# A change to a kernel

A Trainium2 kernel in raw Bass. Each change is traced through the code before it is run; then its result is given, and at the end why.

## The inputs

From the reference program:

~~~python
kernel_name = 'mk_seq_preln_d2_jaxref_r8_9fd5c4'
~~~

The reference program's inputs, by name, type and shape:

~~~text
L0_attn_hidden_states: float32 [1, 1024, 256]
L0_attn_w_qkv: float32 [256, 8192]
L0_attn_w_z: float32 [256, 4096]
L0_attn_w_b: float32 [256, 32]
L0_attn_w_a: float32 [256, 32]
L0_attn_conv_w: float32 [8192, 4]
L0_attn_dt_bias: float32 [32]
L0_attn_A_log: float32 [32]
L0_attn_norm_gamma: float32 [128]
L0_attn_w_out: float32 [4096, 256]
L0_ffn_W1: float32 [512, 256]
L0_ffn_b1: float32 [512]
L0_ffn_W2: float32 [512, 512]
L0_ffn_b2: float32 [512]
L0_ffn_W3: float32 [256, 512]
L0_ffn_b3: float32 [256]
L1_attn_Wq: float32 [256, 256]
L1_attn_bq: float32 [256]
L1_attn_Wk: float32 [256, 256]
L1_attn_bk: float32 [256]
L1_attn_Wv: float32 [256, 256]
L1_attn_bv: float32 [256]
L1_attn_Wo: float32 [256, 256]
L1_attn_bo: float32 [256]
L1_ffn_w_norm: float32 [256]
L1_ffn_w_router: float32 [256, 32]
L1_ffn_w_gate: float32 [32, 256, 176]
L1_ffn_w_up: float32 [32, 256, 176]
L1_ffn_w_down: float32 [32, 176, 256]
L1_ffn_sw_gate: float32 [256, 704]
L1_ffn_sw_up: float32 [256, 704]
L1_ffn_sw_down: float32 [704, 256]
L1_ffn_w_shared_gate: float32 [256, 1]
~~~

## The kernel

This version passes the check below. Parts that the changes do not touch are left out, as marked.

~~~python
from contextlib import ExitStack
import concourse.bass as bass
from concourse import mybir
ALU = mybir.AluOpType
ACT = mybir.ActivationFunctionType
AX_X = mybir.AxisListType.X
F32 = mybir.dt.float32
U32 = mybir.dt.uint32
P = 128
T = 1024
D = 256
KD = D // P
# ... lines 13 to 15 left out
class Alloc:
    psum_banks = None
    def __init__(self, nc, stack, stage, outer=None):
        self.nc, self.stack, self.stage, self.outer = nc, stack, stage, outer
        self.next_bank = 0
        self.sems = []
    def sb(self, name, shape, dtype=F32):
        return self.stack.enter_context(self.nc.sbuf_tensor(f"{self.stage}_{name}", shape, dtype))
    def psum(self, shape):
        first = self.next_bank
        self.next_bank += -(-int(shape[1] * (shape[2] if len(shape) > 2 else 1)) // 512)
        ap = self.psum_banks[:, first:self.next_bank].rearrange("p a b -> p (a b)")
        return ap.rearrange("p (a b) -> p a b", b=shape[2]) if len(shape) > 2 else ap
    def sem(self, name, stage=None):
        stage = stage or self.stage
        if self.outer:
            return self.outer.sem(name, stage)
        self.sems.append(self.stack.enter_context(self.nc.semaphore(f"{stage}_{name}")))
        return self.sems[-1]
    def clear_sems(self):
        with self.nc.Block() as block:
            @block.gpsimd
            def _(pool):
                for s in self.sems:
                    pool.sem_clear(s)
def bc_mid(ap, n):
    p, m = ap.shape
    return ap.unsqueeze(1).to_broadcast([p, n, m])
def bc_last(ap, n):
    p, m = ap.shape
    return ap.unsqueeze(2).to_broadcast([p, m, n])
def layernorm_transposed(nc, a, x, hT, ident, eps, prefetch=None, rms_weight=None, weight_ready=None, xn=None):
# ... lines 48 to 61 left out
    with nc.Block() as block:
# ... lines 63 to 67 left out
        def _(dve):
# ... lines 69 to 94 left out
            for u in range(4):
                dve.wait_ge(s_flip, u + 1)
                kd, half = u // 2, u % 2
                out = hT[:, kd, half * 512:(half + 1) * 512]
                src = flip[u][:].rearrange("p a b -> p (a b)")
                dve.tensor_copy(out, src).then_inc(s_ht, 1)
# ... lines 101 to 111 left out
        def _(pe):
            for u in range(4):
                kd, half = u // 2, u % 2
# ... lines 115 to 119 left out
HK = 16
HD = 2
C = NT
IT = C * HD
# ... lines 124 to 126 left out
G_, NGAM, GAM, TAIL, GAMC, BETA = range(6)
NQ = 6
STEPS = range(HK + 2)
INVERT = range(0, HK)
# ... lines 131 to 133 left out
class Uses:
    def __init__(self, sem, names, steps, before=0):
        self.sem, self.names = sem, names if callable(names) else (lambda h: names)
# ... lines 137 to 141 left out
    def base(self, h):
        return self.start[h]
    def done(self, h, name):
        return self.start[h] + list(self.names(h)).index(name) + 1
    def end(self, h):
        return self.start[h + 1]
    def ahead(self, h, name):
        return self.done(h, name) - 1
QUANTA = [(c, part) for c in range(C) for part in range(3) if (c, part) != (0, 0)]
NQUANTA = len(QUANTA)
PLAN = [
    [("z0", 0)],
    [("p0", None)],
    [("k0", 1), ("p1", None)],
# ... lines 156 to 164 stand in the diff
    [("p5", None), ("flip0", 0)],
    [("norm_k", 1), ("u6a", 3), ("u6b", 0)],
    [("attn0", 1), ("flip1", 2), ("y7_0", 0)],
    [("z3", 1)],
# ... lines 169 to 176 left out
BANK = {name: b for row in PLAN for name, b in row}
# ... lines 178 to 193 left out
def gated_delta(nc, x, hT, consts, d):
    with ExitStack() as stack:
        a = Alloc(nc, stack, "gdn")
        with ExitStack() as inner:
            layernorm_transposed(nc, Alloc(nc, inner, "norm1", a), x, hT, consts["ident"], EPS_LN)
        coef = a.sb("coef", [P, NQ, HK, IT])
        conv_w = a.sb("conv_w", [P, HK, 4, 4])
        gamma = a.sb("gamma", [P, 1])
        powers = a.sb("powers", [P, 2 * C])
# ... lines 203 to 211 stand in the diff
        a = Alloc(nc, stack, "gate", outer)
        w_ba = a.sb("w_ba", [P, KD, 64])
        dt_b = a.sb("dt_b", [P, 32])
        a_log = a.sb("a_log", [P, 32])
# ... lines 216 to 222 left out
        sp = a.sb("sp", [P, C, 32])
        g = a.sb("g", [P, C, 32])
        tot = a.sb("tot", [P, HK * IT])
        diff = a.sb("diff", [P, HK * IT])
        acc = a.psum([P, C, 64])
        cum = a.psum([P, 512])
        total = a.psum([P, 512])
# ... lines 230 to 235 stand in the diff
        s_in = [a.sem(f"in{i}") for i in range(5)]
        s_mm, s_v, s_a, s_cum = a.sem("mm"), a.sem("vector_step"), a.sem("scalar_step"), a.sem("cum")
        def by_head(ap):
            return ap.rearrange("p c (h e) -> p h c e", e=HD)
        def q(k):
            return coef[:, k].rearrange("p h i -> p (h i)")
        def q4(k):
            return coef[:, k].rearrange("p h (c e) -> p h c e", e=HD)
        with nc.Block() as block:
            @block.sync
            def _(sp_):
                sp_.dma_start(w_ba[:], d["w_ba"]).then_inc(s_in[0], 16)
                sp_.dma_start(dt_b[:], d["dt_bias"].to_broadcast([P, 32])).then_inc(s_in[1], 16)
                sp_.dma_start(a_log[:], d["A_log"].to_broadcast([P, 32])).then_inc(s_in[2], 16)
                sp_.dma_start(conv_w[:], d["conv_w"]).then_inc(s_in[3], 16)
                sp_.dma_start(gamma[:], d["gamma"]).then_inc(s_in[4], 16)
                sp_.wait_ge(s_bt, 1)
                sp_.dma_start(beta_dram.rearrange("(half p) t -> p half t", p=P), beta_t[:]).then_inc(s_bstore, 16)
                sp_.wait_ge(s_bstore, 16)
                by_block = beta_dram.rearrange("(h e c) (b i) -> e (c b) h i", e=HD, c=C, i=BLK)
                for e in range(HD):
# ... lines 257 to 265 stand in the diff
                pool.memset(powers[:, C:2 * C], -0.5)
                pool.memset(minus_half[:], -0.5)
            @block.tensor
            def _(pe):
                pe.wait_ge(s_in[0], 16)
                for c in range(C):
                    for kd in range(KD):
                        ins = pe.matmul(acc[:, c], hT[:, kd, c * P:(c + 1) * P], w_ba[:, kd],
# ... lines 274 to 276 left out
                rows = beta_by_e[:].rearrange("p h e c -> p (h e c)")
                for half in range(2):
                    ins = pe.transpose(turned[:, half], rows[:, half * P:(half + 1) * P], consts["ident"][:])
                ins.then_inc(s_turned, 1)
# ... lines 281 to 286 stand in the diff
                act.activation(neg_rate[:], a_log[:], ACT.Exp).then_inc(s_a, 1)
                act.wait_ge(s_v, 2)
                act.activation(e_b[:], ba[:, :, 0:32], ACT.Exp, scale=-1.0).then_inc(s_a, 1)
                act.wait_ge(s_v, 4)
                act.activation(l1[:], ay[:], ACT.Exp, scale=-1.0).then_inc(s_a, 1)
                act.wait_ge(s_v, 7)
                act.activation(ay[:], l1[:], ACT.Ln).then_inc(s_a, 1)
                act.wait_ge(s_v, 11)
                act.wait_ge(s_cum, 2)
                act.activation(q(GAM), diff[:], ACT.Exp).then_inc(s_a, 1)
                act.activation(q(GAMC), tot[:], ACT.Exp).then_inc(s_a, 1)
                act.wait_ge(s_v, 13)
                act.activation(q(TAIL), tot[:], ACT.Exp).then_inc(s_a, 1)
            @block.vector
            def _(dve):
                dve.memset(ones[:], 1.0).then_inc(s_v, 1)
                dve.wait_ge(s_mm, 1)
                dve.tensor_copy(ba[:], acc[:]).then_inc(s_v, 1)
                dve.wait_ge(s_in[1], 16)
                dve.wait_ge(s_v, 2)
                dve.tensor_tensor(y[:], ba[:, :, 32:64], bc_mid(dt_b[:], C), ALU.add).then_inc(s_v, 1)
                dve.wait_ge(s_v, 3)
                dve.scalar_tensor_tensor(ay[:], y[:], -1.0, y[:], ALU.mult, ALU.max).then_inc(s_v, 1)
                dve.wait_ge(s_a, 2)
                dve.tensor_scalar(e_b[:], e_b[:], 1.0, None, ALU.add).then_inc(s_v, 1)
                dve.wait_ge(s_v, 5)
                dve.reciprocal(q4(BETA), by_head(e_b[:])).then_inc(s_v, 1)
                dve.wait_ge(s_v, 6)
                dve.tensor_copy(beta_by_e[:], q4(BETA).rearrange("p h c e -> p h e c")).then_inc(s_beta, 1)
                dve.wait_ge(s_a, 3)
                dve.tensor_scalar(l1[:], l1[:], 1.0, None, ALU.add).then_inc(s_v, 1)
                dve.wait_ge(s_a, 4)
                dve.scalar_tensor_tensor(sp[:], y[:], 0.0, ay[:], ALU.max, ALU.add).then_inc(s_v, 1)
                dve.wait_ge(s_v, 8)
                dve.scalar_tensor_tensor(g[:], sp[:], -1.0, bc_mid(neg_rate[:], C), ALU.mult, ALU.mult).then_inc(s_v, 1)
                dve.wait_ge(s_v, 9)
                dve.tensor_copy(q4(G_), by_head(g[:])).then_inc(s_v, 1)
                dve.wait_ge(s_turned, 1)
                dve.tensor_copy(beta_t[:], turned[:, 0:2]).then_inc(s_bt, 1)
# ... lines 326 to 338 stand in the diff
    y = [a.sb(f"y{j}", [P, T]) for j in range(4)]
    kT = [a.sb(f"kT{i}", [P, T]) for i in range(3)]
    qT = [a.sb(f"qT{i}", [P, T]) for i in range(2)]
    k_tok = [a.sb(f"k_tok{i}", [P, C, P]) for i in range(2)]
    v_s = [a.sb(f"v_s{i}", [P, IT, P]) for i in range(2)]
    k_norm, q_norm = a.sb("k_norm", [P, C]), a.sb("q_norm", [P, C])
    k_root = a.sb("k_root", [P, C])
# ... lines 346 to 352 stand in the diff
    XT = a.sb("XT", [P, BLK // 2, BLK])
    tmp = a.sb("tmp", [P, BLK // 2, BLK])
    own_row = a.sb("own_row", [P, BLK // 2, BLK])
    nd = a.sb("nd", [P, BLK])
    rnd = a.sb("rnd", [P, BLK])
    cb = a.sb("cb", [P, BLK])
    Xh = a.sb("Xh", [P, IT, HALF])
    Y6, Y7 = tmp, Xh
    Uf = [a.sb(f"Uf{i}", [P, IT, P]) for i in range(2)]
    At = [a.sb(f"At{i}", [P, IT, P]) for i in range(2)]
    kd = nc.dram_tensor("kk_blocks", (C, NB, BLK, BLK), F32, kind="Internal").ap()
# ... lines 364 to 377 left out
    bank = [a.psum([P, 4, P]) for i in range(4)]
# ... lines 379 to 383 left out
    def per_head(sem, *names, before=0, steps=INVERT):
        return Uses(a.sem(sem), names, steps, before)
    full = [Uses(a.sem(f"bank{b}_full"), lambda h, b=b: bank_plan(h, b), STEPS) for b in range(4)]
    free = [Uses(a.sem(f"bank{b}_free"), lambda h, b=b: bank_plan(h, b), STEPS) for b in range(4)]
# ... lines 388 to 392 left out
    og_ready = per_head("og_ready", *[f"og{c}" for c in range(C)], steps=SCAN)
    sq_ready = per_head("squares_summed", *[f"sq{c}{e}" for c in range(C) for e in range(HD)], steps=SCAN)
    pair_full = per_head("pair_full", "0", "1", "2", "3", before=4, steps=AHEAD)
    pair_base = per_head("pair_base_written", "0", "1", "2", "3", before=4, steps=AHEAD)
    conv_done = per_head("conv_tap_done", *[f"{j}{t}" for j in range(4) for t in range(3)], before=12, steps=AHEAD)
    w_in_ready = per_head("w_in_loaded", "w", before=1, steps=AHEAD)
    w_z_ready = per_head("w_z_loaded", "w", steps=SCAN)
    w_o_ready = per_head("w_o_loaded", "w", steps=FINISH)
    k_ready = per_head("keys_ready", "k", "sk", before=2, steps=AHEAD)
# ... lines 402 to 408 stand in the diff
    cb_step = per_head("block_scale_step", "nd", "rnd", "cb")
    solve_step = per_head("solve_step", "scale", "init", *[f"{o}{j}" for j in range(BLK - 1) for o in "ma"])
    xd_stored = per_head("inverse_blocks_stored", "0", "1")
    u_loaded = per_head("inverse_blocks_loaded", "0", "1", "2", "3")
    xh_ready = per_head("inverse_blocks_turned", "0", "1", "2")
    x10_ready = per_head("x10_written", "it")
    uf_ready = per_head("inverse_decayed", "0", "1")
    tail_dve = Uses(a.sem("tail_vector"), ["rqs", "rq2", "var0", "var", "fac", "ogn0", "ogn1", "ogn2", "ogn3"], FINISH)
    tail_pow = per_head("tail_pow", "it", steps=FINISH)
    s_const, s_own = a.sem("constants_ready"), a.sem("own_row_loaded")
    s_first_kk, s_first_kneg, s_first_norm, s_first_sum = (a.sem(n) for n in ("first_kk", "first_kneg", "first_norm", "first_norm_read"))
    def flat(ap):
        return ap.rearrange("p a b -> p (a b)")
    def wait(eng, use, value, times=1):
        if value > 0:
            eng.wait_ge(use.sem, value * times)
    with nc.Block() as block:
        @block.sync
        def _(sp):
            def weights(name, use, h, tile):
                sp.dma_start(tile[:], d[name][h]).then_inc(use.sem, 16)
            def key_blocks(h):
                wait(sp, blk_loaded, blk_loaded.base(h), 16)
                for b in range(NB):
                    r = slice(BLK * b, BLK * (b + 1))
                    sp.dma_start(kd[:, b].rearrange("c i j -> i c j"), kneg[h % 2][r, :, r]).then_inc(kd_stored.sem, 16)
                wait(sp, xd_stored, xd_stored.base(h), 16)
                sp.wait_ge(kd_stored.sem, kd_stored.end(h) * 16)
# ... lines 437 to 442 stand in the diff
            weights("w_in", w_in_ready, 1, w_in)
            sp.wait_ge(s_first_kneg, 2)
# ... lines 445 to 450 stand in the diff
                    wait(sp, a_full, a_full.base(h))
                    sp.wait_ge(solve_step.sem, solve_step.end(h))
                    wait(sp, u_loaded, u_loaded.base(h), 16)
                    for s in range(2):
                        sp.dma_start(xd[:, :, :, s].rearrange("k b n i -> (k b) n i"), XT[64 * s:64 * s + 64]).then_inc(xd_stored.sem, 16)
                    sp.wait_ge(xd_stored.sem, xd_stored.end(h) * 16)
                    for b in range(NB):
                        r = slice(BLK * b, BLK * (b + 1))
                        sp.dma_start(Uf[h % 2][r, :, r], xd[:, b].rearrange("k n s i -> (n s) k i")).then_inc(u_loaded.sem, 16)
                if h in AHEAD:
                    for name in ("kk0", "kk1"):
                        sp.wait_ge(free[BANK[name]].sem, free[BANK[name]].done(h, name))
                    key_blocks(h + 1)
                if h in SCAN and h < HK:
# ... lines 465 to 470 stand in the diff
                    sp.wait_ge(full[BANK["out3"]].sem, full[BANK["out3"]].done(h, "out3"))
                    weights("w_o", w_o_ready, h - 1, w_o)
        @block.tensor
        def _(pe):
            def project(u, out):
                j, half = u // 2, u % 2
                for kd_ in range(KD):
                    ins = pe.matmul(out[:, half * 512:(half + 1) * 512], w_in[:, kd_, j * P:(j + 1) * P],
                                    hT[:, kd_, half * 512:(half + 1) * 512], start=kd_ == 0, stop=kd_ == KD - 1)
# ... lines 480 to 490 left out
            def scan_quantum(h, c, part):
                old, cs = (h - 1) % 2, slice(c * P, (c + 1) * P)
                if part == 0:
                    pe.wait_ge(a_free.sem, a_free.ahead(h, f"ks{c}"))
                    pe.matmul(flat(bank_a[:, 0:2]), kT[(h - 1) % 3][:, cs], flat(S[:]), start=True, stop=True).then_inc(a_full.sem, 1)
                    pe.wait_ge(b_free.sem, b_free.ahead(h, f"qs{c}"))
                    pe.matmul(flat(bank_b[:, 0:2]), qT[old][:, cs], flat(S[:]), start=True, stop=True).then_inc(b_full.sem, 1)
                elif part == 1:
                    if c % 4 == 0:
                        pe.wait_ge(uf_ready.sem, uf_ready.base(h) - 1 + c // 4)
                    wait(pe, a_free, a_free.ahead(h, f"tx{c}"))
# ... lines 502 to 505 left out
                else:
                    pe.wait_ge(a_free.sem, a_free.done(h, f"tx{c}"))
                    wait(pe, b_free, b_free.ahead(h, f"o{c}"))
# ... lines 509 to 511 left out
                    if c < C - 1:
                        pe.wait_ge(dt_ready.sem, dt_ready.done(h, f"dt{c}"))
                        pe.matmul(flat(bank_a[:, 0:2]), k_tok[old][:, c], flat(Dt[:]), start=True, stop=True).then_inc(a_full.sem, 1)
            def product(h, name):
                u = int(name[-1]) if name[-1].isdigit() else 0
                par = h % 2
                if name.startswith("p"):
                    if u == 0:
                        pe.wait_ge(w_in_ready.sem, w_in_ready.done(h, "w") * 16)
                    if u % 2 == 0:
                        pe.wait_ge(conv_done.sem, conv_done.ahead(h, f"{u // 2}0"))
# ... lines 523 to 527 left out
                elif name == "k0":
                    pe.wait_ge(k_ready.sem, k_ready.base(h) - 1)
                elif name == "kk0":
                    pe.wait_ge(k_ready.sem, k_ready.done(h, "k"))
                elif name == "norm_k":
                    pe.wait_ge(k_ready.sem, k_ready.done(h, "sk"))
                elif name == "norm_q":
# ... lines 535 to 542 stand in the diff
                    pe.wait_ge(w_o_ready.sem, w_o_ready.done(h, "w") * 16)
                    for k in range(4):
                        pe.wait_ge(free[BANK[f"flip{k}"]].sem, free[BANK[f"flip{k}"]].done(h, f"flip{k}"))
                elif name == "y6a":
                    pe.wait_ge(xh_ready.sem, xh_ready.end(h))
                    pe.wait_ge(free[BANK["y6b"]].sem, free[BANK["y6b"]].ahead(h, "y6b"))
                elif name == "u6a":
                    pe.wait_ge(free[BANK["u6b"]].sem, free[BANK["u6b"]].ahead(h, "u6b"))
                elif name == "y7_0":
# ... lines 552 to 558 stand in the diff
                        c = 2 * u + j
                        for k in range(KD):
                            ins = pe.matmul(flat(bank[b][:, 2 * j:2 * j + 2]), hT[:, k, c * P:(c + 1) * P], w_z[:, k],
                                            start=k == 0, stop=k == KD - 1)
# ... lines 563 to 570 stand in the diff
                    for j in range(4):
                        ins = pe.transpose(bank[b][:, j], kT[h % 3][:, (4 * u + j) * P:(4 * u + j + 1) * P], ident[:])
                    ins.then_inc(full[b].sem, 1)
                elif name.startswith("v"):
                    for j in range(4):
                        c, e = 2 * u + j // 2, j % 2
                        ins = pe.transpose(bank[b][:, j], y[2 + e][:, c * P:(c + 1) * P], ident[:])
                    ins.then_inc(full[b].sem, 1)
                elif name.startswith("flip"):
                    for i in range(4):
                        ins = pe.transpose(bank[b][:, i], og[par][:, 4 * u + i], ident[:])
                    ins.then_inc(full[b].sem, 1)
                elif name.startswith("out"):
# ... lines 584 to 588 left out
                    ins.then_inc(full[b].sem, 1)
                elif name.startswith("attn"):
# ... lines 591 to 593 left out
                    ins.then_inc(full[b].sem, 1)
                elif name == "y6a":
# ... lines 596 to 600 left out
                    ia.then_inc(full[ba].sem, 1)
                    ib.then_inc(full[bb].sem, 1)
                elif name == "u6a":
# ... lines 604 to 610 left out
                    ib.then_inc(full[bb].sem, 1)
                    ia.then_inc(full[ba].sem, 1)
                elif name.startswith("y7"):
# ... lines 614 to 616 left out
                    ins.then_inc(full[b].sem, 1)
                elif name.startswith("u7"):
# ... lines 619 to 623 left out
                    ins.then_inc(full[b].sem, 1)
# ... lines 625 to 644 left out
        def _(act):
            def conv_base(j, head, out, fulls):
                act.wait_ge(pair_full.sem, fulls)
                act.activation(y[j][:], out, ACT.Copy, scale=conv_w[:, head, j, 3:4]).then_inc(pair_base.sem, 1)
# ... lines 649 to 651 left out
            def key_squares(h, before):
                act.wait_ge(k_ready.sem, before)
# ... lines 654 to 670 left out
            def squares(h, c):
# ... lines 672 to 674 left out
                for e in range(HD):
                    wait(act, sq_ready, sq_ready.ahead(h, f"sq{c}{e}"))
                    act.activation(junk[:], og[(h - 1) % 2][:, c * HD + e], ACT.Square,
                                   accum_out=ms[:, c * HD + e:c * HD + e + 1]).then_inc(sq_ready.sem, 1)
# ... lines 679 to 684 stand in the diff
                        if j == 1:
                            act.wait_ge(full[BANK["norm_q"]].sem, full[BANK["norm_q"]].done(h, "norm_q"))
                        elif j >= 2:
# ... lines 688 to 694 stand in the diff
                    if u == 0:
                        wait(act, og_ready, og_ready.base(h))
# ... lines 697 to 706 stand in the diff
                    act.activation(flat(Y6[32:64]), flat(bank[b][:])[32:64], ACT.Copy).then_inc(free[b].sem, 1)
                elif name == "y6b":
                    act.activation(flat(Y6[96:128]), flat(bank[b][:])[96:128], ACT.Copy).then_inc(free[b].sem, 1)
                elif name == "u6a":
                    mine = flat(bank[b][:]).rearrange("p (i n) -> p i n", n=BLK)
                    act.activation(Xh[32:64, :, 0:32], mine[32:64], ACT.Copy).then_inc(x10_ready.sem, 1)
                    act.activation(Uf[par][0:32, :, 32:64], mine[0:32], ACT.Copy).then_inc(free[b].sem, 1)
                elif name == "u6b":
                    mine = flat(bank[b][:]).rearrange("p (i n) -> p i n", n=BLK)
                    act.activation(Uf[par][64:96, :, 96:128], mine[64:96], ACT.Copy).then_inc(free[b].sem, 1)
                elif name.startswith("y7"):
                    act.activation(flat(Y7[64:128, 8 * u:8 * u + 8]), flat(bank[b][:])[64:128], ACT.Copy).then_inc(free[b].sem, 1)
                elif name.startswith("u7"):
                    mine = flat(bank[b][:]).rearrange("p (e c n) -> p e c n", e=HD, n=HALF)
                    dst = Uf[par][:].rearrange("p (e c) i -> p e c i", e=HD)
                    act.activation(dst[0:64, :, 4 * u:4 * u + 4, 64:128], mine[0:64], ACT.Copy).then_inc(free[b].sem, 1)
            def activations(h, k):
                if h in INVERT:
                    conv = conv_done.base(h)
                    if k == 0:
                        act.wait_ge(conv_done.sem, conv - 6)
                        wait(act, b_full, b_full.base(h))
# ... lines 729 to 735 left out
                if h in AHEAD:
                    if k == AT["keys"]:
                        wait(act, a_full, a_full.base(h))
# ... lines 739 to 745 left out
            for u in range(2):
                act.wait_ge(s_first_kk, u + 1)
                act.activation(flat(kneg[0][:, 4 * u:4 * u + 4]), pair[:, 512 * u:512 * u + 512], ACT.Copy, scale=-1.0).then_inc(s_first_kneg, 1)
# ... lines 749 to 758 left out
        def _(dve):
# ... lines 760 to 767 left out
            def scan_quantum(h, c, part):
# ... lines 769 to 778 left out
                else:
# ... lines 780 to 794 left out
                    if c == 0:
                        for k in range(4):
                            b = BANK[f"flip{k}"]
                            if h - 1 in FINISH:
                                dve.wait_ge(full[b].sem, full[b].done(h - 1, f"flip{k}"))
                        dve.tensor_copy(mine, bank_b[:, 0:2]).then_inc(b_free.sem, 1)
                    else:
                        dve.tensor_tensor(mine, bank_b[:, 0:2], O1[:], ALU.add).then_inc(b_free.sem, 1)
                    dve.wait_ge(b_free.sem, b_free.done(h, f"o{c}"))
                    dve.tensor_tensor(mine, mine, gate, ALU.mult).then_inc(og_ready.sem, 1)
            def block_scales(h):
                dve.wait_ge(blk_loaded.sem, blk_loaded.end(h) * 16)
                wait(dve, solve_step, solve_step.base(h))
                diag = flat(A0[:])[:, 0:BLK * BLK:BLK + 1]
                dve.tensor_scalar(nd[:], diag, -1.0, EPS, ALU.mult, ALU.add).then_inc(cb_step.sem, 1)
# ... lines 810 to 812 left out
                dve.tensor_tensor(cb[:], rnd[:], beta_rows[:, h], ALU.mult).then_inc(cb_step.sem, 1)
            def turn_blocks(h):
                dve.wait_ge(u_loaded.sem, u_loaded.end(h) * 16)
# ... lines 816 to 819 left out
            def decay_inverse(h, u):
                b = BANK[f"u7_{u}"]
                dve.wait_ge(free[b].sem, free[b].done(h, f"u7_{u}"))
                part = Uf[h % 2][:].rearrange("p (e c) i -> p e c i", e=HD)[:, :, 4 * u:4 * u + 4]
                mine = Dm[:].rearrange("p (c e) i -> p e c i", e=HD)[:, :, 4 * u:4 * u + 4]
                dve.tensor_tensor(part, part, mine, ALU.mult).then_inc(uf_ready.sem, 1)
            def norm_factors(h):
                dve.wait_ge(tail_pow.sem, tail_pow.done(h, "it"))
                dve.tensor_tensor(fac[:].rearrange("p (c e) -> p c e", e=HD), rs[:].rearrange("p (c e) -> p c e", e=HD),
                                  bc_last(rqs[:], HD), ALU.mult).then_inc(tail_dve.sem, 1)
            def normalize(h, u):
# ... lines 831 to 833 left out
                dve.tensor_tensor(mine, mine, bc_last(fac[:, 4 * u:4 * u + 4], P), ALU.mult).then_inc(tail_dve.sem, 1)
            def evacuate(h, name):
                par, b = h % 2, BANK[name]
                u = int(name[-1]) if name[-1].isdigit() else 0
                if name in ("k0", "k1"):
                    dve.wait_ge(full[b].sem, full[b].done(h, name))
                    dve.tensor_copy(flat(k_tok[par][:, 4 * u:4 * u + 4]), flat(bank[b][:])).then_inc(free[b].sem, 1)
                elif name == "norm_k":
                    dve.wait_ge(full[b].sem, full[b].done(h, name))
                    dve.wait_ge(k_root_ready.sem, k_root_ready.base(h))
                    dve.tensor_scalar(k_norm[:], bank[b][:, 0, 0:C], EPS, None, ALU.add).then_inc(free[b].sem, 1)
                elif name == "norm_q":
                    dve.wait_ge(full[b].sem, full[b].done(h, name))
                    wait(dve, q_root_ready, q_root_ready.base(h))
                    dve.tensor_scalar(q_norm[:], bank[b][:, 0, 0:C], EPS, None, ALU.add).then_inc(free[b].sem, 1)
                elif name.startswith("v"):
                    if u == 0:
                        dve.wait_ge(k_root_ready.sem, k_root_ready.base(h))
                    dve.wait_ge(full[b].sem, full[b].done(h, name))
                    dve.tensor_tensor(v_s[par][:, 4 * u:4 * u + 4].rearrange("p (c e) i -> p c (e i)", e=HD),
                                      bank[b][:].rearrange("p (c e) i -> p c (e i)", e=HD),
                                      bc_last(k_root[:, 2 * u:2 * u + 2], HD * P), ALU.mult).then_inc(free[b].sem, 1)
                elif name.startswith("out"):
# ... lines 857 to 862 stand in the diff
                    for j in range(4):
                        it = 2 * (4 * u + j)
                        ins = dve.tensor_tensor(At[par][:, it:it + 2], bc_mid(bank[b][:, j], 2), Dm[:, it:it + 2], ALU.mult)
                    ins.then_inc(free[b].sem, 1)
            def variance(h):
                dve.wait_ge(q_root_ready.sem, q_root_ready.done(h - 2, "it"))
                dve.tensor_scalar(rqs[:], q_root[h % 2][:], float(P) ** -0.5, None, ALU.mult).then_inc(tail_dve.sem, 1)
                dve.wait_ge(tail_dve.sem, tail_dve.done(h, "rqs"))
                dve.tensor_tensor(rq2[:], rqs[:], rqs[:], ALU.mult).then_inc(tail_dve.sem, 1)
                dve.wait_ge(tail_dve.sem, tail_dve.done(h, "rq2"))
                dve.wait_ge(sq_ready.sem, sq_ready.end(h - 1))
                dve.tensor_tensor(var[:].rearrange("p (c e) -> p c e", e=HD), ms[:].rearrange("p (c e) -> p c e", e=HD),
                                  bc_last(rq2[:], HD), ALU.mult).then_inc(tail_dve.sem, 1)
                dve.wait_ge(tail_dve.sem, tail_dve.done(h, "var0"))
                dve.tensor_scalar(var[:], var[:], 1.0 / P, EPS, ALU.mult, ALU.add).then_inc(tail_dve.sem, 1)
# ... lines 878 to 881 left out
            for j in range(4):
                for t in range(3):
                    conv_tap(j, t, 0, first_pairs[j], j + 1, 3 * j + t)
                if j == 1:
# ... lines 886 to 891 stand in the diff
                        scan_quantum(h, *QUANTA[k])
                    if h in FINISH:
                        if k == AT["variance"]:
                            variance(h)
# ... lines 896 to 899 left out
                    if k == AT["turn"] and h in INVERT:
# ... lines 901 to 905 left out
                    if h in AHEAD:
                        for j, t in TAPS.get(k, ()):
                            conv_tap(j, t, h + 1, pair, pair_base.done(h, str(j)), conv_done.ahead(h, f"{j}{t}"))
                    if k in INVERSE and h in INVERT:
                        decay_inverse(h, INVERSE.index(k))
            for u in range(4):
                b = BANK[f"out{u}"]
# ... lines 913 to 929 stand in the diff
                pool.wait_ge(cb_step.sem, cb_step.done(h, "cb"))
                pool.tensor_tensor(A0[:], A0[:], bc_mid(cb[:], BLK), ALU.mult).then_inc(solve_step.sem, 1)
                wait(pool, xd_stored, xd_stored.base(h), 16)
                pool.tensor_tensor(XT[:], own_row[:], bc_mid(cb[:], BLK // 2), ALU.mult).then_inc(solve_step.sem, 1)
                for j in range(BLK - 1):
                    n, m = j // 2 + 1, BLK - 1 - j
                    pool.wait_ge(solve_step.sem, solve_step.ahead(h, f"m{j}"))
                    pool.tensor_tensor(tmp[:, 0:n, 0:m], bc_last(XT[:, 0:n, j], m), bc_mid(A0[:, j, j + 1:BLK], n),
# ... lines 938 to 946 stand in the diff
            for h in STEPS:
                if h in INVERT:
                    b = BANK["norm_q"]
                    pool.wait_ge(free[b].sem, free[b].done(h, "norm_q"))
                    pool.tensor_tensor(q_root[h % 2][:], q_norm[:], powers[:, C:2 * C], ALU.pow).then_inc(q_root_ready.sem, 1)
# ... lines 952 to 963 stand in the diff
                    b = BANK["u6a"]
                    pool.wait_ge(full[b].sem, full[b].done(h, "u6a"))
                    eliminate(h + 1)
F1 = 512
NF = F1 // P
def perceptron(nc, x, hT, consts, d, load_experts):
    with ExitStack() as stack:
        a = Alloc(nc, stack, "mlp")
# ... lines 972 to 978 left out
        loaded = {n: a.sem(f"{n}_loaded") for n in names}
        def prefetch(sp):
            for n in names:
                src = d[f"mlp_{n}"]
                sp.dma_start(tiles[n][:], src.to_broadcast([P, D]) if n == "b3" else src).then_inc(loaded[n], 16)
# ... lines 984 to 987 left out
        bank = [a.psum([P, 512]) for i in range(4)]
# ... lines 989 to 991 left out
        with nc.Block() as block:
            @block.tensor
            def _(pe):
                pe.wait_ge(loaded["w1"], 16)
                for n, (l, half, f) in enumerate(units):
# ... lines 997 to 1000 left out
                    if l == 1 and f == 0:
                        pe.wait_ge(s_relu, NF * (half + 1))
                    src, w, nk = (hT, w1, KD) if l == 0 else (h[0], w2, NF)
# ... lines 1004 to 1035 left out
NH = 4
DH = D // NH
def attention(nc, x, hT, consts, d):
    ident = consts["ident"]
    with ExitStack() as stack:
# ... lines 1041 to 1046 left out
        def prefetch(sp):
            for n in names:
                src = d[f"attn_{n}"]
# ... lines 1050 to 1065 left out
        bank = [score[0][:, 0:512], score[1][:, 0:512], flip[0][:].rearrange("p a b -> p (a b)"), mix[:]]
        s_full, s_qk, s_v = a.sem("proj_ready"), a.sem("qk_written"), a.sem("v_written")
# ... lines 1068 to 1103 left out
        rows = [(hh, t) for hh in range(NH) for t in range(NT)]
# ... lines 1105 to 1189 left out
        with nc.Block() as block:
            @block.tensor
            def _(pe):
                for u in range(4):
                    f, half = u // 2, u % 2
# ... lines 1195 to 1208 left out
            def _(act):
                for u in range(4):
                    f, half = u // 2, u % 2
# ... lines 1212 to 1225 left out
TOPK = 4
# ... lines 1227 to 1232 left out
def mixture(nc, x, hT, consts, d, w_gu, gu_loaded, buf, ybuf, s_zeroed, out):
    ident = consts["ident"]
    with ExitStack() as stack:
# ... lines 1236 to 1240 left out
        rows = a.sb("rows", [P, NT * TOPK], U32)
# ... lines 1242 to 1249 left out
        def prefetch(sp):
            for n in names:
                src = d[f"moe_{n}"]
# ... lines 1253 to 1263 left out
def route_and_share(nc, a, x, hT, consts, xn, w_r, iota, loaded, sw_gu, sw_down, rows, wv, buf, s_zeroed):
    N = NT * TOPK
    before_, ones = consts["before"], a.sb("ones", [P, P])
# ... lines 1267 to 1290 left out
    s_lg, s_ones, s_r, s_e = a.sem("logits_ready"), a.sem("ones_ready"), a.sem("routing_step"), a.sem("exp_step")
# ... lines 1292 to 1295 left out
    with nc.Block() as block:
# ... lines 1297 to 1349 left out
        def _(dve):
            def hidden(n):
                half, f = units[n]
# ... lines 1353 to 1424 left out
def experts(nc, a, consts, d, w_gu, gu_loaded, buf, ybuf):
    ident = consts["ident"]
    be = [a.sb(f"be{i}", [P, D]) for i in range(UN)]
# ... lines 1428 to 1590 left out
def combine(nc, a, x, rows, wv, ybuf, out):
# ... lines 1592 to 1595 left out
    with nc.Block() as block:
        @block.gpsimd
        def _(pool):
            for n in range(NT * TOPK):
                if n >= NB:
                    pool.wait_ge(s_sum, n - NB + 1)
                pool.indirect_dma_start(out=yg[n % NB][:], out_offset=None, in_=ybuf,
                                        in_offset=bass.IndirectOffsetOnAxis(ap=rows[:, n:n + 1], axis=0)).then_inc(s_g[n % NB], 16)
        @block.vector
        def _(dve):
            for n in range(NT * TOPK):
# ... lines 1607 to 1610 left out
                dve.scalar_tensor_tensor(x[:, t], yg[n % NB][:], wv[:, n:n + 1], x[:, t], ALU.mult, ALU.add).then_inc(s_sum, 1)
        @block.sync
        def _(sp):
            o = out.rearrange("a (t p) n -> p (a t) n", p=P)
            for t in range(NT):
# ... lines 1616 to 1627 stand in the diff
    zeros = a.sb("zeros", [P, D])
    s_const = [a.sem(f"const_{n}_loaded") for n in CONSTS]
    with nc.Block() as block:
        @block.sync
        def _(sp):
            sp.dma_start(x[:], d["x"].rearrange("(t p) n -> p t n", p=P)).then_inc(s_x, 16)
            for n, s in zip(CONSTS, s_const):
                sp.dma_start(consts[n][:], d[n]).then_inc(s, 16)
# ... lines 1636 to 1645 left out
def program(nc, d, out, stages=4):
    with ExitStack() as stack:
        a = Alloc(nc, stack, "main")
        Alloc.psum_banks = stack.enter_context(nc.psum_tensor("psum_banks", [P, 8, 512], F32))
        x = a.sb("x", [P, NT, D])
        hT = a.sb("hT", [P, KD, T])
        buf = nc.dram_tensor("expert_rows", (E * CAP, D), F32, kind="Internal").ap()
        ybuf = nc.dram_tensor("expert_out", (E * CAP, D), F32, kind="Internal").ap()
        s_zeroed = a.sem("expert_rows_zeroed")
        consts = load_constants(nc, a, d, x, buf, s_zeroed)
        gated_delta(nc, x, hT, consts, d)
        w_gu = a.sb("w_gu", [P, E, KD, 2 * FE])
        gu_loaded = [a.sem(f"w_gu{i}_loaded") for i in range(4)]
# ... lines 1659 to 1674 left out
                sp.wait_ge(s_out, 16)
def shape_constants():
    import numpy as np
    j, i = np.indices((P, P))
# ... lines 1679 to 1685 stand in the diff
    def rows(w):
        w = np.asarray(w)
        return w.reshape(w.shape[0] // P, P, -1).transpose(1, 0, 2)
    out = {"x": np.asarray(inp["L0_attn_hidden_states"]).reshape(T, D)}
    w = rows(inp["L0_attn_w_qkv"])
    q, k, v = w[..., :2048], w[..., 2048:4096], w[..., 4096:]
    q, k = (m.reshape(P, KD, HK, P) for m in (q, k))
    v = v.reshape(P, KD, HK, 2 * P)
    out["w_in"] = np.concatenate([k, q, v], -1).transpose(2, 0, 1, 3)
# ... lines 1695 to 1734 left out
~~~

## The check

Each version is built for the chip and then run in the instruction-level simulator with its race detector on. The run must end, and the outputs must be finite and agree with the reference within bounds. A version can fail by a data race, a semaphore race, a deadlock, NaN or inf, wrong values, a read of memory that it has not written, or a refusal by the build. The simulator fills memory that was never written with NaN and refuses most reads of bytes that still belong to an earlier tile. The race detector takes semaphore waits and drains, with what follows from them, as order. Queue order serves between TensorE's matmuls and transposes, except in the row-tile case below; on another engine it does not order a compute instruction's write after an earlier compute instruction's read, whatever the distance. It also counts as data races, when nothing orders them, two engines on one PSUM bank and 32-partition quadrant, reads included; two matmuls from different row tiles of one tiling mode into one bank and quadrant; and two Pool instructions in which different Q7 cores both read or both write the same 16 partitions, the cores being counted from each operand's start partition. A wait on an engine's compute instruction covers its earlier compute instructions. Most reads of SBUF or PSUM bytes last written under another tensor's name are refused, padding included.

## Change 1, to the kernel above

~~~diff
--- before.py
+++ after.py
@@ -156,9 +156,9 @@
     [("k1", 2), ("z1", 3)],
     [("norm_q", 0)],
     [("v0", 1), ("v1", 2), ("v2", 3)],
-    [("p2", None), ("decay0", 1)],
-    [("p3", None), ("decay1", 2), ("decay2", 0)],
-    [("decay3", 0)],
+    [("p2", None)],
+    [("p3", None)],
+    [("decay0", 0), ("decay1", 1), ("decay2", 2), ("decay3", 3)],
     [("kk0", 1), ("kk1", 3), ("v3", 0)],
     [("y6a", 3), ("y6b", 0), ("z2", 1)],
     [("p4", None)],
@@ -203,9 +203,9 @@
         minus_half = a.sb("minus_half", [P, IT])
         beta_rows = a.sb("beta_rows", [P, HK, BLK])
         S = a.sb("S", [P, HD, P])
-        gate_coefficients(nc, a, hT, consts, d, coef, conv_w, gamma, powers, minus_half, beta_rows)
+        cum_rows = gate_coefficients(nc, a, hT, consts, d, coef, conv_w, gamma, powers, minus_half, beta_rows)
         with ExitStack() as inner:
-            heads(nc, Alloc(nc, inner, "heads", a), x, hT, consts, d, coef, conv_w, gamma, powers, minus_half, S, beta_rows)
+            heads(nc, Alloc(nc, inner, "heads", a), x, hT, consts, d, coef, conv_w, gamma, powers, minus_half, S, beta_rows, cum_rows)
         a.clear_sems()
 def gate_coefficients(nc, outer, hT, consts, d, coef, conv_w, gamma, powers, minus_half, beta_rows):
     with ExitStack() as stack:
@@ -230,6 +230,9 @@
         turned = a.psum([P, 4, P])
         beta_by_e = a.sb("beta_by_e", [P, HK, HD, C])
         beta_t = a.sb("beta_t", [P, 2, P])
+        cum_t = a.sb("cum_t", [P, 2, 2, P])
+        cum_dram = nc.dram_tensor("cum_dram", (2, HK * IT, P), F32, kind="Internal").ap()
+        s_cturned, s_ct, s_cstore = a.sem("cum_turned"), a.sem("cum_turned_copied"), a.sem("cum_stored")
         beta_dram = nc.dram_tensor("beta_dram", (HK * HD * C, P), F32, kind="Internal").ap()
         s_beta, s_turned, s_bt = a.sem("beta_regrouped"), a.sem("beta_turned"), a.sem("beta_turned_copied")
         s_bstore, s_bload = a.sem("beta_stored"), a.sem("beta_rows_loaded")
@@ -257,9 +260,13 @@
                     for s in range(2):
                         p0 = 64 * s + 32 * e
                         sp_.dma_start(beta_rows[p0:p0 + 32], by_block[e]).then_inc(s_bload, 16)
+                sp_.wait_ge(s_ct, 2)
+                for sign in range(2):
+                    sp_.dma_start(cum_dram[sign].rearrange("(half p) t -> p half t", p=P), cum_t[:, sign]).then_inc(s_cstore, 16)
                 sp_.wait_ge(s_in[3], 16)
                 sp_.wait_ge(s_in[4], 16)
                 sp_.wait_ge(s_bload, 64)
+                sp_.wait_ge(s_cstore, 32)
             @block.gpsimd
             def _(pool):
                 pool.memset(powers[:, 0:C], 0.5)
@@ -281,6 +288,10 @@
                 pe.wait_ge(s_v, 10)
                 pe.matmul(cum[:, 0:HK * IT], consts["upto"][:], q(G_), start=True, stop=True).then_inc(s_cum, 1)
                 pe.matmul(total[:, 0:HK * IT], ones[:], q(G_), start=True, stop=True).then_inc(s_cum, 1)
+                pe.wait_ge(s_v, 11)
+                for half in range(2):
+                    ins = pe.transpose(turned[:, 2 + half], diff[:, half * P:(half + 1) * P], consts["ident"][:])
+                ins.then_inc(s_cturned, 1)
             @block.scalar
             def _(act):
                 act.wait_ge(s_in[2], 16)
@@ -326,13 +337,17 @@
                 dve.wait_ge(s_cum, 2)
                 dve.tensor_copy(tot[:], total[:, 0:HK * IT])
                 dve.tensor_copy(diff[:], cum[:, 0:HK * IT]).then_inc(s_v, 1)
+                dve.wait_ge(s_cturned, 1)
+                dve.tensor_copy(cum_t[:, 0], turned[:, 2:4]).then_inc(s_ct, 1)
+                dve.tensor_scalar(cum_t[:, 1], turned[:, 2:4], -1.0, None, ALU.mult).then_inc(s_ct, 1)
                 dve.wait_ge(s_a, 6)
                 dve.tensor_scalar(q(NGAM), q(GAM), -1.0, None, ALU.mult).then_inc(s_v, 1)
                 dve.wait_ge(s_v, 11)
                 dve.tensor_tensor(tot[:], tot[:], diff[:], ALU.subtract).then_inc(s_v, 1)
                 dve.wait_ge(s_a, 7)
-def heads(nc, a, x, hT, consts, d, coef, conv_w, gamma, powers, minus_half, S, beta_rows):
-    ident, upto, after = consts["ident"], consts["upto"], consts["after"]
+        return cum_dram
+def heads(nc, a, x, hT, consts, d, coef, conv_w, gamma, powers, minus_half, S, beta_rows, cum_rows):
+    ident, upto = consts["ident"], consts["upto"]
     w_in = a.sb("w_in", [P, KD, 4 * P])
     w_z = a.sb("w_z", [P, KD, HD * P])
     w_o = a.sb("w_o", [P, HD, D])
@@ -346,7 +361,9 @@
     q_root = [a.sb(f"q_root{i}", [P, C]) for i in range(2)]
     ones_col = a.sb("ones_col", [P, 1])
     z = a.sb("z", [P, C, HD * P])
-    gU = [a.sb(f"gU{g}", [P, 4, P]) for g in range(4)]
+    row_from = [a.sb(f"row_from{i}", [P, 4, P]) for i in range(2)]
+    row_to = [a.sb(f"row_to{i}", [P, 4, P]) for i in range(2)]
+    limit = a.sb("limit", [P, P])
     Dm = a.sb("Dm", [P, IT, P])
     kneg = [a.sb(f"kneg{i}", [P, C, P]) for i in range(2)]
     A0 = a.sb("A0", [P, BLK, BLK])
@@ -402,7 +419,8 @@
     act_ready = per_head("silu_ready", "q", "sq", "v0", "v1")
     k_root_ready = per_head("key_root_ready", "it", before=1, steps=AHEAD)
     q_root_ready = per_head("query_root_ready", "it")
-    gu_ready = per_head("g_columns_ready", "0", "1", "2", "3")
+    rows_loaded = per_head("gate_rows_loaded", "to", "from")
+    s_ones, s_limit = a.sem("rows_of_ones"), a.sem("limit_written")
     dm_ready = per_head("decay_masked", "0", "1", "2", "3")
     kd_stored = per_head("kk_blocks_stored", "0", "1", "2", "3")
     blk_loaded = per_head("kk_blocks_loaded", "0", "1", "2", "3")
@@ -437,6 +455,10 @@
                 for g in range(4):
                     sp.dma_start(A0[32 * g:32 * g + 32].rearrange("p i j -> p (i j)"),
                                  kd.rearrange("c b i j -> (c b) (i j)")).then_inc(blk_loaded.sem, 16)
+            def gate_rows(h):
+                for sign, rows in enumerate([row_to, row_from]):
+                    src = cum_rows[sign, IT * h:IT * (h + 1)].rearrange("(g s) t -> g s t", g=4)
+                    sp.dma_start(rows[h % 2][sign:P:32], src).then_inc(rows_loaded.sem, 16)
             sp.dma_start(w_in[:], d["w_in"][0]).then_inc(w_in_ready.sem, 16)
             sp.dma_start(own_row[:], d["own_row"]).then_inc(s_own, 16)
             sp.wait_ge(pair_full.sem, 4)
@@ -445,6 +467,9 @@
             key_blocks(0)
             weights("w_z", w_z_ready, 0, w_z)
             weights("w_o", w_o_ready, 0, w_o)
+            sp.wait_ge(s_ones, 4)
+            gate_rows(0)
+            gate_rows(1)
             sp.wait_ge(s_const, 1)
             for h in STEPS:
                 if h in INVERT:
@@ -465,6 +490,8 @@
                     sp.wait_ge(full[BANK["z3"]].sem, full[BANK["z3"]].done(h, "z3"))
                     weights("w_z", w_z_ready, h, w_z)
                 if h + 2 < HK:
+                    sp.wait_ge(full[BANK["decay3"]].sem, full[BANK["decay3"]].done(h, "decay3"))
+                    gate_rows(h + 2)
                     sp.wait_ge(pair_full.sem, pair_full.done(h, "3"))
                     weights("w_in", w_in_ready, h + 2, w_in)
                 if h in FINISH and h <= HK:
@@ -535,8 +562,11 @@
                     pe.wait_ge(act_ready.sem, act_ready.done(h, "sq"))
                 elif name == "v0":
                     pe.wait_ge(act_ready.sem, act_ready.done(h, "v1"))
-                elif name.startswith("decay"):
-                    pe.wait_ge(gu_ready.sem, gu_ready.done(h, str(u)))
+                elif name == "decay0":
+                    pe.wait_ge(rows_loaded.sem, rows_loaded.end(h) * 16)
+                    for g in range(1, 4):
+                        more = free[BANK[f"decay{g}"]]
+                        wait(pe, more, more.ahead(h, f"decay{g}"))
                 elif name.startswith("flip"):
                     pe.wait_ge(tail_dve.sem, tail_dve.done(h, f"ogn{u}"))
                 elif name == "out0":
@@ -552,7 +582,7 @@
                     pe.wait_ge(x10_ready.sem, x10_ready.done(h, "it"))
                 elif name == "u7_0":
                     pe.wait_ge(free[BANK["u6b"]].sem, free[BANK["u6b"]].done(h, "u6b"))
-                if name not in ("y6b", "u6b"):
+                if name not in ("y6b", "u6b", "decay1", "decay2", "decay3"):
                     wait(pe, free[b], free[b].ahead(h, name))
                 if name.startswith("z"):
                     for j in range(2):
@@ -563,8 +593,13 @@
                     ins.then_inc(full[b].sem, 1)
                 elif name.startswith("kk"):
                     key_products(bank[b], u, kT[(h + 1) % 3]).then_inc(full[b].sem, 1)
-                elif name.startswith("decay"):
-                    pe.matmul(flat(bank[b][:]), after[:], flat(gU[u][:]), start=True, stop=True).then_inc(full[b].sem, 1)
+                elif name == "decay0":
+                    for s in range(4):
+                        for g in range(4):
+                            r, out = slice(32 * g, 32 * g + 2), bank[BANK[f"decay{g}"]]
+                            ins = pe.matmul(out[:, s], row_from[par][r, s], row_to[par][r, s], start=True, stop=True)
+                            if s == 3:
+                                ins.then_inc(full[BANK[f"decay{g}"]].sem, 1)
                 elif name.startswith("norm"):
                     norms(bank[b][:, 0], y[int(name == "norm_q")]).then_inc(full[b].sem, 1)
                 elif name.startswith("k"):
@@ -679,6 +714,11 @@
             def evacuate(h, name):
                 par, b = h % 2, BANK[name]
                 u = int(name[-1]) if name[-1].isdigit() else 0
+                if name.startswith("decay"):
+                    act.wait_ge(free[b].sem, free[b].done(h, name))
+                    part = flat(Dm[:, 4 * u:4 * u + 4])
+                    act.activation(part, part, ACT.Exp).then_inc(dm_ready.sem, 1)
+                    return
                 if name.startswith("p"):
                     if u % 2:
                         j = u // 2
@@ -688,7 +728,7 @@
                             act.wait_ge(full[BANK["v3"]].sem, full[BANK["v3"]].done(h, "v3"))
                         conv_base(j, h + 1, pair[:], pair_full.done(h, str(j)))
                     return
-                if not (name[0] in "zuy" or name[:2] in ("kk", "fl", "de")):
+                if not (name[0] in "zuy" or name[:2] in ("kk", "fl")):
                     return
                 act.wait_ge(full[b].sem, full[b].done(h, name))
                 if name.startswith("z"):
@@ -697,10 +737,6 @@
                     act.activation(z[:, 2 * u:2 * u + 2].rearrange("p a b -> p (a b)"), flat(bank[b][:]), ACT.Silu).then_inc(free[b].sem, 1)
                 elif name.startswith("kk"):
                     act.activation(flat(kneg[1 - par][:, 4 * u:4 * u + 4]), flat(bank[b][:]), ACT.Copy, scale=-1.0).then_inc(free[b].sem, 1)
-                elif name.startswith("decay"):
-                    if u == 0:
-                        wait(act, uf_ready, uf_ready.base(h))
-                    act.activation(flat(Dm[:, 4 * u:4 * u + 4]), flat(bank[b][:]), ACT.Exp).then_inc(free[b].sem, 1)
                 elif name.startswith("flip"):
                     act.activation(flat(ogT[:, 4 * u:4 * u + 4]), flat(bank[b][:]), ACT.Copy, scale=gamma[:]).then_inc(free[b].sem, 1)
                 elif name == "y6a":
@@ -857,6 +893,9 @@
                     dve.wait_ge(full[b].sem, full[b].done(h, name))
                     xs = flat(x[:, 2 * u:2 * u + 2])
                     dve.tensor_tensor(xs, xs, flat(bank[b][:]), ALU.add).then_inc(free[b].sem, 1)
+                elif name.startswith("decay"):
+                    dve.wait_ge(full[b].sem, full[b].done(h, name))
+                    dve.tensor_tensor(Dm[:, 4 * u:4 * u + 4], bank[b][:], bc_mid(limit[:], 4), ALU.min).then_inc(free[b].sem, 1)
                 elif name.startswith("attn"):
                     dve.wait_ge(full[b].sem, full[b].done(h, name))
                     dve.wait_ge(dm_ready.sem, dm_ready.done(h, str(2 * u + 1)))
@@ -886,6 +925,7 @@
                     dve.wait_ge(s_first_norm, 1)
                     dve.tensor_scalar(k_norm[:], pair[:, 0:C], EPS, None, ALU.add).then_inc(s_first_sum, 1)
             block_scales(0)
+            dve.wait_ge(s_limit, 1)
             for h in STEPS:
                 for k in range(NQUANTA):
                     if h in SCAN:
@@ -913,17 +953,6 @@
                 dve.wait_ge(free[b].sem, free[b].done(HK + 1, f"out{u}"))
         @block.gpsimd
         def _(pool):
-            def columns_of_g(h, g):
-                if h:
-                    b = BANK[f"decay{g}"]
-                    pool.wait_ge(full[b].sem, full[b].done(h - 1, f"decay{g}"))
-                src = coef[:, G_, h, 4 * g:4 * g + 4]
-                pool.tensor_tensor(gU[g][:], bc_mid(upto[:], 4), bc_last(src, P), ALU.mult).then_inc(gu_ready.sem, 1)
-            def mask_decay(h, g):
-                b = BANK[f"decay{g}"]
-                pool.wait_ge(free[b].sem, free[b].done(h, f"decay{g}"))
-                part = Dm[:, 4 * g:4 * g + 4]
-                pool.tensor_tensor(part, part, bc_mid(upto[:], 4), ALU.mult).then_inc(dm_ready.sem, 1)
             def key_root():
                 pool.tensor_tensor(k_root[:], k_norm[:], powers[:, 0:C], ALU.pow).then_inc(k_root_ready.sem, 1)
             def eliminate(h):
@@ -938,9 +967,11 @@
                                        ALU.mult).then_inc(solve_step.sem, 1)
                     pool.wait_ge(solve_step.sem, solve_step.done(h, f"m{j}"))
                     pool.tensor_tensor(XT[:, 0:n, j + 1:BLK], XT[:, 0:n, j + 1:BLK], tmp[:, 0:n, 0:m], ALU.add).then_inc(solve_step.sem, 1)
+            for i in range(2):
+                pool.memset(row_from[i][:], 1.0).then_inc(s_ones, 1)
+                pool.memset(row_to[i][:], 1.0).then_inc(s_ones, 1)
+            pool.tensor_scalar(limit[:], upto[:], 1e30, -1e30, ALU.mult, ALU.add).then_inc(s_limit, 1)
             pool.wait_ge(s_own, 16)
-            for g in range(4):
-                columns_of_g(0, g)
             pool.wait_ge(s_first_sum, 1)
             key_root()
             eliminate(0)
@@ -952,12 +983,7 @@
                 if h in FINISH:
                     pool.wait_ge(tail_dve.sem, tail_dve.done(h, "var"))
                     pool.tensor_tensor(rs[:], var[:], minus_half[:], ALU.pow).then_inc(tail_pow.sem, 1)
-                if h in INVERT:
-                    for g in range(4):
-                        mask_decay(h, g)
                 if h in AHEAD:
-                    for g in range(4):
-                        columns_of_g(h + 1, g)
                     b = BANK["norm_k"]
                     pool.wait_ge(free[b].sem, free[b].done(h, "norm_k"))
                     key_root()
@@ -1616,12 +1642,11 @@
                 sp.wait_ge(s_sum, TOPK * (t + 1))
                 sp.dma_start(o[:, t], x[:, t]).then_inc(s_out, 16)
             sp.wait_ge(s_out, 16 * NT)
-CONSTS = ["ident", "upto", "after", "before"]
+CONSTS = ["ident", "upto", "before"]
 def load_constants(nc, a, d, x, buf, s_zeroed):
     consts = {
         "ident": a.sb("ident", [P, P]),
         "upto": a.sb("upto", [P, P]),
-        "after": a.sb("after", [P, P]),
         "before": a.sb("before", [P, P]),
     }
     s_x, s_zero = a.sem("x_loaded"), a.sem("zero_row_ready")
@@ -1679,7 +1704,7 @@
     p, n, r = np.indices((P, BLK // 2, BLK))
     own = r == 2 * n + p // HALF
     f = np.float32
-    return {"ident": np.eye(P, dtype=f), "upto": (j <= i).astype(f), "after": (j > i).astype(f), "before": (j < i).astype(f),
+    return {"ident": np.eye(P, dtype=f), "upto": (j <= i).astype(f), "before": (j < i).astype(f),
             "own_row": own.astype(f)}
 def layouts(inp):
     import numpy as np
~~~

### Trace

1. The diff, in order.
- PLAN: decay0..3 move from rows 6, 7 and 8 (banks 1, 2, 0, 0) into row 8 (banks 0, 1, 2, 3). The row count is unchanged.
- `gated_delta`: passes `cum_rows` from the gate stage to `heads`.
- Gate: new `cum_t`, `cum_dram`, `s_cturned`, `s_ct`, `s_cstore`. Adds two PE transposes into `turned[:, 2:4]`, two DVE copies (one negated), two stores and a wait for 32.
- `heads` tiles: `gU` goes; `row_from`, `row_to` (two each) and `limit` come. Semaphore `gu_ready` goes; `rows_loaded`, `s_ones`, `s_limit` come.
- SP: `gate_rows(0)`, `gate_rows(1)` at the start, `gate_rows(h + 2)` in the loop.
- PE: `decay0` issues 16 matmuls with K=2 into four banks; decay1..3 issue nothing.
- ACT: Exp in place on `Dm`, counted in `dm_ready`. DVE: min with `limit` into `Dm`, counted in `free`.
- Pool: memsets and `limit` replace `columns_of_g` and `mask_decay`.
- Constant `after` is removed.

2. Gate counts. `s_v` reaches 1 ones, 2 ba, 3 y, 4 ay, 5 e_b, 6 BETA, 7 l1, 8 sp, 9 g, 10 G_, 11 diff. PE's new `pe.wait_ge(s_v, 11)` therefore follows the `diff` copy. Could PE write the `turned` bank while DVE reads `turned[:, 0:2]`? The `beta_t` copy stands before the `diff` copy on DVE, so the wait for 11 covers it. DVE then waits for `s_cturned` before reading columns 2:4. NGAM remains 12 and the subtraction 13, as ACT's `act.wait_ge(s_v, 13)` expects. No cycle: PE needs 11, and DVE passes 11 before it waits for PE.

3. Stores. SP waits `s_ct` 2, issues two stores on `s_cstore` and waits 32, which is their full total. `cum_dram` is written before the gate block ends. Row index is 16h + it across 256 rows, which matches `q(k)` flattened as (h i).

4. Arithmetic. `enumerate([row_to, row_from])` puts +cum in `row_to` at partitions 0, 32, 64, 96 and -cum in `row_from` at 1, 33, 65, 97; the other row of each pair stays 1.0 from the memset. The product is cum_i - cum_j. `limit` is 0 where j <= i and -1e30 elsewhere, so min followed by Exp gives the masked decay. Values close.

5. Operands and space. K=2 slices start at 0, 32, 64, 96, legal row positions by the Trainium skill's tensor engine page. Row tile g writes only bank g, so no two row tiles share a bank. Each column block is a single start/stop matmul, so clearing the written-bits loses nothing. The new `heads` tiles take 8192 + 512 bytes per partition against 8192 for `gU` and 512 for `after`: net zero in that stage.

6. Bank handover. `decay0` waits `free` of its own bank (norm_q before it) and, through `more.ahead`, of banks 1, 2, 3 (v0, v1, v2). Each `full` increment sits on the s == 3 matmul of its bank. DVE waits `full`, frees, and kk0 on bank 1 then waits for decay1's free. This closes.

7. `Dm` reuse. ACT's removed `wait(act, uf_ready, uf_ready.base(h))` guarded the overwrite against `decay_inverse(h - 1, ...)`. Does DVE now write `Dm` unordered after its own earlier reads? PE's uf_ready wait for c = 4 comes at quantum 12, after row 8, so it does not serve. But decay0 waits for v0, v1, v2 and norm_q, all freed by DVE in step h, later in DVE order than the inverse of h-1. A wait on an engine's compute instruction covers its earlier compute instructions, and DVE then waits on `full`. Ordered. ACT's Exp waits `free[b]` of that decay; attn waits `dm_ready` for group 2u+1.

8. `rows_loaded`. The names are "to", "from" in INVERT, so base(0) = 0, end(0) = 2, end(1) = 4. PE waits `pe.wait_ge(rows_loaded.sem, rows_loaded.end(h) * 16)`: 32 at h=0, 64 at h=1, 512 at h=15. The producers at the start are
`sp.wait_ge(s_ones, 4)`, `gate_rows(0)`, `gate_rows(1)`, `sp.wait_ge(s_const, 1)`.
Each `gate_rows` issues two DMAs, each `.then_inc(rows_loaded.sem, 16)`. So four DMAs totalling 64 are in flight on one semaphore with no wait between them. Can the wait for 32 be met by the wrong increments? Yes: 16 from `row_to[1]` and 16 from `row_from[1]` make 32 while `row_to[0]` and `row_from[0]` are still landing, as do mixtures of partial counts.

9. Does anything else order `gate_rows(0)` before that wait? SP's later loop waits do not read this semaphore, and PE has no other wait on the row buffers. Queue order does not help: the Trainium skill's DMA page says completion is not FIFO per issuing engine, and that two DMAs in flight sharing one semaphore let a wait pass before the earlier has landed; it asks for one semaphore per in-flight slot.

10. Middle trip. At h=5 SP waits for decay3 of head 5 and issues `gate_rows(7)`. Head 6's wait is 14 * 16 = 224, while head 7's two DMAs may be adding toward 256 and head 6's pair has never been waited for. The ambiguity recurs. At the last trip, h=15, nothing newer is in flight and 512 is the full total. The older streams differ: `w_in` for h+2 is issued only after `pair_full.done(h, "3")`, which follows PE's wait for the previous load, so only one load is pending.

11. The same event makes the PE reads of `row_to[0]` and `row_from[0]` unordered with their DMA writes, a data race as consequence. The root is a wait that different increments can meet, present in the printed program at the very first decay whatever the timing.

12. Remaining places. Reuse of a row buffer waits for `full` of decay3, the last of the 16 matmuls, so that write after read closes. `s_ones` 4 and `s_limit` 1 are full totals from Pool alone. The DVE and ACT calls of `evacuate` are left out, so their order inside a row is not checked.

13. Weighing. Values, banks, space and the `Dm` handover close. The shared `rows_loaded` semaphore with two heads' loads in flight does not close and is met at h=0. The forecast is a semaphore race, with a report as a data race on the row tiles the nearest alternative.

Verdict before the run: it fails with a semaphore race (chance of passing: 8 in 100).

### Result

The version failed with a semaphore race.

~~~text
SemaphoreRace: PE (I-902) waits for semaphore $158 heads_gate_rows_loaded >= 32, which can be met by SP (I-326) (incremented it to 16), SP (I-327) (incremented it to 32) and also by SP (I-328) (incremented it to 48), SP (I-329) (incremented it to 64): on hardware the wait may pass after either.
~~~

## Trying a fix

Step 8 found this. PE (I-902) waits for $158 >= 32 at head 0; I-326 and I-327 are head 0's row loads, I-328 and I-329 head 1's, raising it to 64. The repair needs one semaphore per buffer parity, which also cures step 10's later trips.

~~~diff
--- before.py
+++ after.py
@@ -420,5 +420,5 @@
     k_root_ready = per_head("key_root_ready", "it", before=1, steps=AHEAD)
     q_root_ready = per_head("query_root_ready", "it")
-    rows_loaded = per_head("gate_rows_loaded", "to", "from")
+    rows_loaded = [a.sem(f"gate_rows_loaded{i}") for i in range(2)]
     s_ones, s_limit = a.sem("rows_of_ones"), a.sem("limit_written")
     dm_ready = per_head("decay_masked", "0", "1", "2", "3")
@@ -459,5 +459,5 @@
                 for sign, rows in enumerate([row_to, row_from]):
                     src = cum_rows[sign, IT * h:IT * (h + 1)].rearrange("(g s) t -> g s t", g=4)
-                    sp.dma_start(rows[h % 2][sign:P:32], src).then_inc(rows_loaded.sem, 16)
+                    sp.dma_start(rows[h % 2][sign:P:32], src).then_inc(rows_loaded[h % 2], 16)
             sp.dma_start(w_in[:], d["w_in"][0]).then_inc(w_in_ready.sem, 16)
             sp.dma_start(own_row[:], d["own_row"]).then_inc(s_own, 16)
@@ -564,5 +564,5 @@
                     pe.wait_ge(act_ready.sem, act_ready.done(h, "v1"))
                 elif name == "decay0":
-                    pe.wait_ge(rows_loaded.sem, rows_loaded.end(h) * 16)
+                    pe.wait_ge(rows_loaded[par], 32 * (h // 2 + 1))
                     for g in range(1, 4):
                         more = free[BANK[f"decay{g}"]]
~~~

Each head adds 32 to its parity's semaphore, so the waits are 32 at heads 0 and 1, 64 at heads 2 and 3, and 256 at heads 14 and 15. Loads for h + 2 follow decay3 of h, hence PE's wait for h, so no uncounted increment is unordered. One more semaphore is taken. The main risk is a second fault behind the first, such as the left-out order of evacuations in row 8. Chance of passing: 82 in 100.

The patched version passed the check.

The pass confirms that the patched version has no fault left that the check reports, the left-out evacuation order in row 8 included; it was not run on a chip. The patch cures the fault: a wait can now be met only by its own head's loads and older ones. Both heads' prefetches stay in flight, and the price is one semaphore. The three edits form one repair. A semaphore per parity is not the only one that would serve: SP could also wait for one head's row loads to land before it issues the next head's, which would keep only one head's loads in flight.

## Why change 1 failed

The deciding rule is in the Trainium skill's DMA page: two DMAs in flight sharing one semaphore let a wait pass early. Before the change `gu_ready` was counted by Pool alone, whose increments come in order. The page reports stale data observed on trn2 from this pattern, so a chip could multiply partly loaded rows.

The trace in hindsight. The forecast before the run was right. Step 8 decided it and holds; step 9 rightly found no other order.

Step 3 treats two stores on `s_cstore` with a wait for 32 as sound, which holds because 32 is their whole total. Step 10's count at h=5 holds as well.

Step 12 notes that the calls of `evacuate` are left out. The patched version touches only the row semaphores, so its pass bears out, for the simulator, what steps 6 and 7 concluded, and settles that doubt. Step 11's data race on the row tiles is the same fault, and the patched version lacks it.

To carry over. When a change prefetches DMA loads into two alternating buffers, look, for each wait, at every increment of its semaphore that the wait does not count. Such an increment must be ordered after the wait, or after the increments that the wait counts. If a later buffer's load has neither order, give each buffer its own semaphore, or make the issuing engine wait for the earlier loads before it issues the later one.
